# A change to a kernel

A Trainium2 kernel in raw Bass. Each change is traced through the code before it is run; then its result is given, and at the end why.

## The inputs

From the reference program:

~~~python
kernel_name = 'mk_vit_tower_d1_tok_img512_r4_0ab9c4'
~~~

The reference program's inputs, by name, type and shape:

~~~text
x: float32 [128, 3, 224, 224]
L0_tok_W: float32 [128, 2352]
L0_tok_b: float32 [128]
L0_tok_class_token: float32 [1, 128]
L0_tok_pos_embed: float32 [65, 128]
L0_attn_W_c: float32 [256, 128]
L0_ffn_ln_in_g: float32 [128]
L0_ffn_ln_in_b: float32 [128]
L0_ffn_router_w: float32 [128, 16]
L0_ffn_router_b: float32 [16]
L0_ffn_ew1: float32 [16, 128, 512]
L0_ffn_eb1: float32 [16, 512]
L0_ffn_ew2: float32 [16, 512, 128]
L0_ffn_eb2: float32 [16, 128]
L0_ffn_sw1: float32 [128, 256]
L0_ffn_sb1: float32 [256]
L0_ffn_sw2: float32 [256, 128]
L0_ffn_sb2: float32 [128]
L0_ffn_ff_ln_g: float32 [128]
L0_ffn_ff_ln_b: float32 [128]
L0_ffn_ff_w1: float32 [128, 512]
L0_ffn_ff_b1: float32 [512]
L0_ffn_ff_w2: float32 [512, 128]
L0_ffn_ff_b2: float32 [128]
~~~

## The kernel

This version passes the check below. Parts that the changes do not touch are left out, as marked.

~~~python
from contextlib import ExitStack
import numpy as np
import concourse.bass as bass
from concourse import mybir
F32 = mybir.dt.float32
F32R = mybir.dt.float32r
BF16 = mybir.dt.bfloat16
U32 = mybir.dt.uint32
I32 = mybir.dt.int32
ALU = mybir.AluOpType
ACT = mybir.ActivationFunctionType
AX = mybir.AxisListType
P = 128
D = 128
BATCH, CH, IMG, PATCH = 128, 3, 224, 28
NP = IMG // PATCH
SEQ = NP * NP
KROWS = CH * PATCH
# ... lines 19 to 21 left out
GTOK = GT * P
GIMG = GTOK // SEQ
GROUPS = PATCH_TILES // GT
TOKENS = TILES * P
E, DH, DS = 16, 512, 256
EC, SC = DH // P, DS // P
TOPK = 2
TEMP = 0.7
SHARED = 0.25
EPS = 1e-5
EROWS = 256
EH = EROWS // P
CAP = -(-TOKENS // EROWS) * EROWS + EROWS
# ... lines 35 to 44 stand in the diff
V_EB1, V_EB2 = 0, E * EC
V_SB1 = V_EB2 + E
V_SB2 = V_SB1 + SC
V_FB1 = V_SB2 + 1
V_FB2 = V_FB1 + EC
V_LG, V_LB, V_FG, V_FB, V_TB = V_FB2 + 1, V_FB2 + 2, V_FB2 + 3, V_FB2 + 4, V_FB2 + 5
V_END = V_TB + 1
def constants():
    c = np.zeros((P, C_END), np.float32)
    c[:, C_ID:C_ID + P] = np.eye(P)
    row = np.arange(P) % SEQ
    c[:, C_MASK:C_MASK + SEQ] = np.arange(SEQ)[None] < row[:, None]
# ... lines 57 to 64 left out
def build(nc, consts, x, tok_w, tok_b, cls_tok, pos, w_c, ln_g, ln_b, r_w, r_b, ew1, eb1, ew2, eb2,
          sw1, sb1, sw2, sb2, f_g, f_b, fw1, fb1, fw2, fb2, out):
    with ExitStack() as ctx:
        def sb(name, shape, dt=F32):
            return ctx.enter_context(nc.sbuf_tensor(name, shape, dt))
        def sem(name):
            return ctx.enter_context(nc.semaphore(name))
        def dram(name, shape, dt=F32):
            return nc.dram_tensor(name, shape, dt, kind="Internal").ap()
        z_rows = dram("z_rows", [ZROWS, D])
        y_rows = dram("y_rows", [EXPERT_TILES * EROWS, D])
        r_dram = dram("r_dram", [P, TILES, D])
        ht_dram = dram("ht_dram", [P, TILES, P])
        cst = sb("cst", [P, C_END])
        ident = cst[:, C_ID:C_ID + P]
        mask = cst[:, C_MASK:C_MASK + SEQ]
        iota = cst[:, C_IOTA:C_IOTA + E]
        pref = sb("pref", [P, P], BF16)
        ones = sb("ones", [P, P], BF16)
        neghalf = sb("neghalf", [P, 2 * GT])
        spare = sb("spare", [P, 1])
# ... lines 86 to 92 stand in the diff
        hcls = sb("hcls", [P, D])
        vcls = sb("vcls", [P, D])
        pos_all = sb("pos_all", [P, TILES * TOPK])
        w_all = sb("w_all", [P, TILES * TOPK])
        base = sb("base", [P, E])
        XCOLS = GIMG * NP * IMG
        XZ = XCOLS // 4
# ... lines 100 to 106 stand in the diff
            assert carved[0] <= 2 * XCOLS
            return region[:, carved[0] - n:carved[0]]
        W = EC * P
        w1b = [carve(W) for _ in range(4)]
        w2b = [carve(W).rearrange("p (c d) -> p c d", c=EC) for _ in range(4)]
        zin = [carve(EH * D).rearrange("p (h d) -> p h d", h=EH) for _ in range(4)]
        h2T = [carve(EROWS) for _ in range(2)]
        ehT = [carve(EC * EROWS).rearrange("p (c r) -> p c r", c=EC) for _ in range(2)]
        eyT = [carve(EROWS) for _ in range(2)]
        yout = [carve(EH * D).rearrange("p (h d) -> p h d", h=EH) for _ in range(2)]
        sw1_t = carve(DS)
        sw2_t = carve(SC * D).rearrange("p (c d) -> p c d", c=SC)
        fw1_t = carve(DH)
        fw2_t = carve(EC * D).rearrange("p (c d) -> p c d", c=EC)
        gat = [carve(GT * TOPK * D).rearrange("p (t k d) -> p t k d", t=GT, k=TOPK) for _ in range(2)]
        shs = carve(SC * GTOK).rearrange("p (c r) -> p c r", c=SC)
        shF = carve(GTOK)
        moe = carve(GT * D).rearrange("p (t d) -> p t d", t=GT)
        z4 = carve(GT * D).rearrange("p (t d) -> p t d", t=GT)
# ... lines 126 to 129 left out
        r_res = carve(TILES * D)
# ... lines 131 to 133 left out
        xf = sb("xf", [P, SLOTS * 2 * GTOK])
        xpair = [xf[:, u * 2 * GTOK:(u + 1) * 2 * GTOK].rearrange("p (t j) -> p t j", j=2) for u in range(SLOTS)]
# ... lines 136 to 139 left out
        def tm(name):
            return sb(name, [P, GT, D])
# ... lines 142 to 147 left out
        xs = sb("xs", [P, GIMG, SEQ])
# ... lines 149 to 197 left out
        zeros = sb("zeros", [P, EH * D])
        zsrc = zeros[:, :].rearrange("p (h d) -> p h d", h=EH)
        bank = [ctx.enter_context(nc.psum_tensor(f"bank{i}", [P, 512], F32)) for i in range(8)]
        def tiles_of(b, w=D):
            return bank[b][:, 0:GT * w].rearrange("p (t d) -> p t d", t=GT)
        pa = bank[0]
        t1, t2, s_ps, t3 = tiles_of(2), bank[3], tiles_of(1), bank[5]
        c_ps, w_ps, t4, t5 = bank[2], bank[3], tiles_of(4), bank[5]
        l_ps = bank[6][:, 0:GT * E].rearrange("p (t e) -> p t e", t=GT)
        p_ps = bank[7][:, 0:(GT + 1) * E].rearrange("p (t e) -> p t e", t=GT + 1)
        w_laid, pads_zeroed = sem("w_laid"), sem("pads_zeroed")
        ld_id, ld_const, ld_w = sem("ld_id"), sem("ld_const"), sem("ld_w")
        memset_done, dve_setup = sem("memset_done"), sem("dve_setup")
# ... lines 211 to 217 stand in the diff
        var1_ready, rstd1_ready, xh_ready, vp_ready = sem("var1_ready"), sem("rstd1_ready"), sem("xh_ready"), sem("vp_ready")
        t2_done, xT_ready, s_done, smax_ready = sem("t2_done"), sem("xT_ready"), sem("s_done"), sem("smax_ready")
        e_ready, a_ready, t3_done, aT_ready = sem("e_ready"), sem("a_ready"), sem("t3_done"), sem("aT_ready")
        c_done, cT_ready, w_done, th_ready = sem("c_done"), sem("cT_ready"), sem("w_done"), sem("th_ready")
        t4_done, var2_ready, rstd2_ready, z_ready = sem("t4_done"), sem("var2_ready"), sem("rstd2_ready"), sem("z_ready")
        r_ready, t5_done, hT_ready, l_done = sem("r_ready"), sem("t5_done"), sem("hT_ready"), sem("l_done")
        rs_ready = sem("rs_ready")
        gate_ready, gexp_ready, m2_ready, p_done, pos_ready = (
            sem("gate_ready"), sem("gexp_ready"), sem("m2_ready"), sem("p_done"), sem("pos_ready"))
        dve_step = sem("dve_step")
        r_free, hT_free = sem("r_free"), sem("hT_free")
        z_free = [sem(f"z_free{u}") for u in range(2)]
# ... lines 230 to 255 left out
        DVE_STEPS, DVE_STEPS3 = A_STEPS + R_STEPS, 3
        def bc(ap, shape):
            return ap.to_broadcast(shape)
        def groups(eng, first, last, body):
            assert (last - first) % 2 == 0
            with eng.Fori(0, (last - first) // 2) as i:
                for j in range(first, first + 2):
                    body(i * 2 + j, j % 2, i + j // 2)
        def one(body, g):
            body(g, g % 2, g // 2)
        def plain(eng):
            eng.sem_inc(wait_carried, 1)
# ... lines 268 to 274 stand in the diff
            if i >= SLOTS:
                eng.wait_ge(xpair_used, g * PAIRS + (i + 1 - SLOTS))
            elif not (isinstance(g, int) and g == 0):
                eng.wait_ge(xpair_used, (g - 1) * PAIRS + (max(range(i, PAIRS, SLOTS)) + 1))
        def zero_tails(eng, first):
            eng.wait_ge(tail_ready, 1)
            with eng.Fori(0, E // 8) as e:
                rows = [eng.value_load(tail[0:1, bass.ds(e * 4 + (first + n), 1)], min_val=0, max_val=ZROWS - EROWS)
                        for n in range(4)]
                for row in rows:
                    eng.dma_start(z_rows[bass.ds(row, EROWS)].rearrange("(h p) d -> p h d", p=P), zsrc)\
                       .then_inc(tails_zeroed, 16)
        block = ctx.enter_context(nc.Block())
        @block.sync
        def _(sp):
            def load_x(g, k):
                for b in range(GIMG):
                    dst = xb[k][0:KROWS].rearrange("p (b n w) -> p b n w", b=GIMG, n=NP)[:, b]
                    for c in range(CH):
                        src = x[bass.ds(g * GIMG + b, 1), c].rearrange("o (n y) w -> y (o n) w", y=PATCH)
                        sp.dma_start(dst[c:KROWS:CH], src).then_inc(x_loaded[k], 16)
            def reload_x(g, k):
                sp.wait_ge(xpair_used, (g - 1) * PAIRS)
                load_x(g, k)
            def stores(r, k, h, nt=GT):
                tile = r * GT - GT if nt == GT else PATCH_TILES
                sp.wait_ge(hT_ready, r + 1)
                sp.dma_start(ht_dram[:, bass.ds(tile, nt)],
                             hT[:, 0:nt * P].rearrange("p (t c) -> p t c", t=nt)).then_inc(hT_free, 16)
                sp.wait_ge(r_ready, r + 1)
# ... lines 305 to 314 stand in the diff
            def step(g, k, h):
                reload_x(g + 2, k)
                stores(g, k, h)
            reload_x(2, 0)
            stores(0, 0, 0, 1)
            groups(sp, 1, GROUPS - 3, step)
            one(step, GROUPS - 3)
            one(stores, GROUPS - 2)
            one(stores, GROUPS - 1)
            one(stores, GROUPS)
            zero_tails(sp, 0)
            def expert_weights(j, n):
# ... lines 327 to 342 left out
            sp.wait_ge(xpair_used, GROUPS * PAIRS)
            sp.wait_ge(tab_ready, 1)
            expert_weights(0, 0)
            rows = [first_row(j) for j in range(4)]
# ... lines 347 to 350 left out
            expert_rows(0, 0, rows[0])
            for j in range(1, 4):
                expert_rows(j, j, rows[j])
# ... lines 354 to 356 left out
            for dst, src in ((sw1_t, sw1), (sw2_t, sw2.rearrange("(c p) d -> p c d", p=P)), (fw1_t, fw1),
                             (fw2_t, fw2.rearrange("(c p) d -> p c d", p=P))):
                sp.dma_start(dst, src).then_inc(w3_loaded, 16)
# ... lines 360 to 366 left out
            sp.dma_start(r_res[:, PATCH_TILES * D:], r_dram[:, PATCH_TILES]).then_inc(r_loaded, 16)
# ... lines 368 to 374 left out
            def store_out(q, nt=GT):
                sp.wait_ge(out_ready, q + 2)
                res = r_res.rearrange("p (t d) -> p t d", d=D)
                for t in range(nt):
                    if nt == GT:
                        dst = out[bass.ds(q * GIMG + 2 * t, 2), 1:SEQ + 1]
                    else:
                        dst = out[:, 0]
                    sp.dma_start(dst, res[:, bass.ds(q * GT + t, 1)].rearrange("p o d -> p (o d)"))\
# ... lines 384 to 398 left out
        def _(act):
            loads = [(vecs[V_EB1:V_EB2], eb1.rearrange("e (c p) -> (e c) p", p=P)),
                     (vecs[V_EB2:V_SB1], eb2), (vecs[V_SB1:V_SB2], sb1.rearrange("(c p) -> c p", p=P)),
                     (vecs[V_SB2:V_FB1], sb2.unsqueeze(0)), (vecs[V_FB1:V_FB2], fb1.rearrange("(c p) -> c p", p=P)),
                     (vecs[V_FB2:V_LG], fb2.unsqueeze(0)), (vecs[V_LG:V_LB], ln_g.unsqueeze(0)),
                     (vecs[V_LB:V_FG], ln_b.unsqueeze(0)), (vecs[V_FG:V_FB], f_g.unsqueeze(0)),
                     (vecs[V_FB:V_TB], f_b.unsqueeze(0)), (vecs[V_TB:V_END], tok_b.unsqueeze(0)),
                     (pos_t[0:SEQ], pos[1:SEQ + 1]), (pos_t[SEQ:P], pos[1:SEQ + 1]),
                     (hcls[:, :], cls_tok[0].partition_broadcast(P)), (pos0, pos[0].partition_broadcast(P)),
                     (wc[:, :, :], w_c.rearrange("(k f) o -> f k o", k=2)), (rw[:, :], r_w),
                     (rb[:, :], r_b.partition_broadcast(P))]
            assert len(loads) == N_LOADS
# ... lines 411 to 421 stand in the diff
            act.wait_ge(setup_t, 2)
            act.activation(xclsT, bank[7][:, P:2 * P], ACT.Copy).then_inc(xclsT_ready, 1)
# ... lines 424 to 435 stand in the diff
            def take_x(g):
                act.wait_ge(t2_done, g + 1)
                act.activation(xT, t2[:, :], ACT.Copy)
                act.activation(xs[:, :, 0:SEQ - 1], t2[:, :].rearrange("p (i s) -> p i s", s=SEQ)[:, :, 0:SEQ - 1],
                               ACT.Copy).then_inc(xT_ready, 1)
            def take_z(g, k, h, nt=GT):
                if not (isinstance(g, int) and g == 0):
                    act.wait_ge(hT_free, g * 16)
                act.wait_ge(t5_done, g + 1)
                act.activation(hT[:, 0:nt * P], t5[:, 0:nt * P], ACT.Identity, scale=col(V_LG), bias=col(V_LB))\
                   .then_inc(hT_ready, 1)
            def take_r(g, k, h, nt=GT):
                if not (isinstance(g, int) and g == 0):
# ... lines 449 to 459 left out
            def take_a(g):
                act.wait_ge(t3_done, g + 1)
                act.activation(aT[:, :], t3[:, :], ACT.Copy).then_inc(aT_ready, 1)
            def take_c(g):
                act.wait_ge(c_done, g + 1)
                act.activation(cT[:, :], c_ps[:, :], ACT.Copy).then_inc(cT_ready, 1)
            def take_w(g, nt=GT):
                act.wait_ge(w_done, g + 1)
                act.activation(th[:, 0:nt * P], w_ps[:, 0:nt * P], ACT.Tanh, scale=0.5).then_inc(th_ready, 1)
            def body(g, k, h, ahead=2, nt=GT):
                def high(lo, hi):
                    if ahead:
                        copy_act(g + 1, 1 - k, h + k, lo, hi)
# ... lines 473 to 491 stand in the diff
                high_next(2, 3)
                take_w(g + 1)
                high_next(3, 4)
            take_w(0, 1)
            copy_act(0, 0, 0, 0, PAIRS)
            copy_act(1, 1, 0, 0, 1)
            take_patch(0)
            copy_act(1, 1, 0, 1, 4)
            body(0, 0, 0, nt=1)
            groups(act, 1, GROUPS - 3, body)
            one(body, GROUPS - 3)
            body(GROUPS - 2, 0, GROUPS // 2 - 1, ahead=1)
            body(GROUPS - 1, 1, GROUPS // 2 - 1, ahead=0)
# ... lines 505 to 508 left out
            def take_in(j, n):
                act.wait_ge(h2l_ready, j - 1) if n > 1 else None
                act.wait_ge(tin_done, j + 1)
                act.activation(h2T[n % 2], bank[0][:, 0:EROWS], ACT.Identity, scale=col(V_LG), bias=col(V_LB))\
                   .then_inc(h2T_ready, 1)
            def silus(j, n, ahead=True):
                ex = act.value_load(ejc[0:1, bass.ds(j, 1)], min_val=0, max_val=E - 1)
                bias = [cols[:, bass.ds(ex * EC + c, 1)] for c in range(EC)]
                for c in range(EC):
                    if c == 2 and ahead:
                        take_in(j + 1, n + 1)
                    act.wait_ge(up_done, j * EC + c + 1)
                    act.activation(ehT[n % 2][:, c], bank[1 + c][:, 0:EROWS], ACT.Silu, bias=bias[c])\
# ... lines 522 to 532 left out
            for j in range(EXPERT_TILES - 4, EXPERT_TILES):
                silus(j, j, ahead=j + 1 < EXPERT_TILES)
            def silu3(n, b, dst, bias, w):
                act.wait_ge(u_done, n + 1)
                act.activation(dst[:, 0:w], bank[b][:, 0:w], ACT.Silu, bias=bias).then_inc(u_used, 1)
# ... lines 538 to 540 left out
            def sh_out(q, nt=GT):
                act.wait_ge(shd_done, q + 1)
                act.activation(shF[:, 0:nt * P], bank[3][:, 0:nt * P], ACT.Identity, scale=SHARED, bias=sb2q[:, 0:1])\
                   .then_inc(shF_ready, 1)
            def z_in(q, nt=GT):
                act.wait_ge(tz_done, q + 1)
                act.activation(h4T[:, 0:nt * P], bank[5][:, 0:nt * P], ACT.Identity, scale=col(V_FG), bias=col(V_FB))
                act.activation(h4h[:, 0:nt * P], bank[5][:, 0:nt * P], ACT.Identity, scale=col(V_FG), bias=col(V_FB))\
# ... lines 549 to 552 left out
            def ff_out(q, nt=GT):
                act.wait_ge(ffd_done, q + 1)
                act.activation(oF[:, 0:nt * P], bank[4][:, 0:nt * P], ACT.Identity, bias=col(V_FB2)).then_inc(oF_ready, 1)
            def ht_high(q, k, h, nt=GT):
                act.wait_ge(ht_loaded[k], h * 16 + 16)
                act.activation(hth[:, 0:nt * P], ht3[k][:, 0:nt * P], ACT.Copy).then_inc(hth_ready, 1)
# ... lines 559 to 585 left out
        def _(pool):
            pool.memset(neghalf[:, :], -0.5).then_inc(memset_done, 1)
            def rstd(var_ready, n, dst, var, ready):
                pool.wait_ge(var_ready, n)
                pool.tensor_tensor(dst, var, neghalf[:, 0:var.shape[1]], ALU.pow).then_inc(ready, 1)
            pool.wait_ge(memset_done, 2)
            for u in range(2):
                at = E * CAP + u * EROWS
                pool.dma_start(z_rows[at:at + EROWS].rearrange("(h p) d -> p h d", p=P), zsrc).then_inc(z_free[u], 16)
# ... lines 595 to 618 left out
            pool.tensor_tensor(past, past, bc(dsh[:, :].unsqueeze(1), [P, TILES * TOPK, E]), ALU.mult)\
# ... lines 620 to 632 left out
            def gather(q, k, s, nt=GT):
                if s == 0:
                    pool.wait_ge(idx_ready, q + 1)
                if not (isinstance(q, int) and q < 2):
# ... lines 637 to 655 left out
            gather(2, 0, 0)
            step3(0, 0, 0)
            groups(pool, 1, GROUPS - 3, step3)
            step3(GROUPS - 3, 1, GROUPS // 2 - 2, a=1)
            step3(GROUPS - 2, 0, GROUPS // 2 - 1, b=1, a=0)
            step3(GROUPS - 1, 1, GROUPS // 2 - 1, b=0, a=0)
        @block.vector
        def _(dve):
            dve.memset(ones[:, :], 1.0)
            dve.memset(a_bd[:, :, :], 0.0)
            dve.memset(zeros[:, :], 0.0)
            dve.memset(one_e[:, :], 1.0)
# ... lines 668 to 679 stand in the diff
            def link(ins):
                n[0] += 1
                ins.then_inc(dve_setup, 1)
            def settle():
                dve.wait_ge(dve_setup, n[0])
            link(dve.tensor_copy(pref[:, :], cst[:, C_PREF:C_PREF + P]))
            link(dve.tensor_copy(base[:, :], cst[:, C_BASE:C_BASE + E]))
            link(dve.tensor_tensor(hcls[:, :], hcls[:, :], pos0, ALU.mult))
            settle()
            link(dve.bn_stats(st[:, 0], hcls[:, :]))
            settle()
            link(dve.bn_aggr(mv[:, 0], st[:, 0]))
# ... lines 692 to 701 left out
            def stats(src, nt, st, mv, link, settle):
                for t in range(nt):
                    ins = dve.bn_stats(st[:, t], src(t))
                settle(link(ins))
                plain(dve)
                for t in range(nt):
                    ins = dve.bn_aggr(mv[:, t], st[:, t])
                settle(link(ins))
            def normalise(dst, src, mv, scale, nt):
                for t in range(nt):
                    ins = dve.tensor_scalar(dst[:, t], src[:, t], mv[:, t, 0:1], scale[:, t:t + 1],
                                            ALU.subtract, ALU.mult)
                return ins
            mask3 = bc(mask.unsqueeze(1), [P, GT, SEQ])
            def attend_norm(g, k, link, settle):
# ... lines 717 to 729 stand in the diff
                slot = r * nk - nk if nt == GT else PATCH_TILES * TOPK
                def link(ins):
                    m[0] += 1
                    ins.then_inc(dve_step, 1)
# ... lines 734 to 753 stand in the diff
                src = h[1 - k][:, 0:nt] if nt == GT else hcls[:, :].unsqueeze(1)
                settle(link(dve.scalar_tensor_tensor(out=h2[:, 0:nt], in0=t4[:, 0:nt], scalar=0.5, in1=src,
                                                     op0=ALU.mult, op1=ALU.add)))
                stats(lambda t: h2[:, t], nt, st2, mv2, link, settle)
                dve.tensor_scalar(var2[:, 0:nt], mv2[:, 0:nt, 1], EPS, None, ALU.add)
                dve.tensor_scalar(var2[:, GT:GT + nt], mv2[:, 0:nt, 1], 1.0 + EPS, EPS * EPS, ALU.mult, ALU.add)\
                   .then_inc(var2_ready, 1)
                if attn:
                    dve.wait_ge(s_done, r + 1)
                    for i in range(2):
                        q = slice(i * SEQ, (i + 1) * SEQ)
                        ins = dve.tensor_tensor(s_t[q], s_ps[q, :, q], mask3[q], ALU.mult)
                    settle(link(ins))
# ... lines 767 to 773 stand in the diff
                                             in1=bc(vcls[:, :].unsqueeze(1), [P, GT, D]), op0=ALU.mult,
                                             op1=ALU.add).then_inc(vp_ready, 1)
                    dve.wait_ge(e_ready, r + 1)
                    settle(link(dve.tensor_reduce(sm[:, :], s_t[:, :, :], AX.X, ALU.add)))
                    link(dve.tensor_tensor(s_t[:, :, :], s_t[:, :, :], mask3, ALU.mult))
                    settle(link(dve.reciprocal(rsm[:, :], sm[:, :])))
                    for i in range(2):
# ... lines 781 to 794 stand in the diff
                for t in range(nt):
                    ins = dve.max(m8[:, t], lg[:, t])
                settle(link(ins))
                plain(dve)
                for t in range(nt):
                    ins = dve.max_index(i8[:, t], m8[:, t], lg[:, t])
                i8_step = link(ins)
                top = m8[:, 0:nt, 0:1]
                dve.tensor_tensor(d18[:, 0:nt, 0:E], lg[:, 0:nt], bc(top, [P, nt, E]), ALU.subtract)
                dve.tensor_tensor(d18[:, 0:nt, E:E + TOPK], m8[:, 0:nt, 0:TOPK], bc(top, [P, nt, TOPK]),
                                  ALU.subtract).then_inc(gate_ready, 1)
                settle(i8_step)
                settle(link(dve.tensor_copy(i2[:, 0:nk].rearrange("p (t k) -> p t k", k=TOPK), i8[:, 0:nt, 0:TOPK])))
                settle(link(dve.tensor_tensor(oh[:, 0:nk], bc(iota.unsqueeze(1), [P, nk, E]),
# ... lines 809 to 815 stand in the diff
                base4 = bc(base[:, :].unsqueeze(1), [P, nt, E])
                for s in range(TOPK):
                    ins = dve.tensor_tensor(pp[:, 0:nt, s], p_ps[:, 0:nt], base4, ALU.add)
                pp_step = link(ins)
                settle(gsm_step)
                gsm_step = link(dve.reciprocal(rgsm[:, 0:nt], gsm[:, 0:nt]))
                settle(pp_step)
# ... lines 823 to 829 stand in the diff
                settle(pp_step)
# ... lines 831 to 842 stand in the diff
            body(GROUPS - 2, 0, GROUPS // 2 - 1, ahead=1)
            body(GROUPS - 1, 1, GROUPS // 2 - 1, ahead=0)
            body(GROUPS, 0, GROUPS // 2, attn=False, ahead=0)
            dve.wait_ge(dve_step, GROUPS * DVE_STEPS + R_STEPS)
            dve.tensor_copy(tail[:, :], base[0:1, :]).then_inc(tail_ready, 1)
            n[0] = 0
            def tlink(ins):
                n[0] += 1
                ins.then_inc(tab_step, 1)
                dve.wait_ge(tab_step, n[0])
            ebase = cst[:, C_BASE:C_BASE + E]
            tlink(dve.tensor_tensor(cnt[:, :], base[:, :], ebase, ALU.subtract))
# ... lines 855 to 868 left out
            tlink(dve.tensor_scalar(ejc[:, :], bank[6][0:1, 0:EXPERT_TILES], float(E - 1), None, ALU.min))
            dve.tensor_copy(rowj[:, :], bank[6][0:1, P:P + EXPERT_TILES]).then_inc(tab_ready, 1)
            grid = [P, TILES * TOPK, E]
            dve.tensor_tensor(past, bc(pos_all[:, :].unsqueeze(2), grid), bc(ebase.unsqueeze(1), grid), ALU.is_ge)\
               .then_inc(past_ready, 1)
            dve.wait_ge(tab_ready, 1)
            def down_bias(j, n):
# ... lines 876 to 878 left out
                dve.tensor_scalar(eyT[n % 2], bank[5 + n % 2][:, 0:EROWS], bias, None, ALU.add).then_inc(eyT_ready, 1)
            def rows_out(j, n, h_):
                if n > 1:
                    dve.wait_ge(y_free[n % 2], h_ * 16)
                dve.wait_ge(tout_done, j + 1)
                dve.tensor_copy(yout[n % 2], bank[7][:, 0:EROWS].rearrange("p (h d) -> p h d", h=EH)).then_inc(yout_ready, 1)
# ... lines 885 to 896 left out
            def step2(j, n, q=0):
                static = isinstance(j, int)
# ... lines 899 to 915 left out
            for w, high, low in ((fw1_t, fw1h, fw1l), (sw1_t, sw1h, sw1l)):
                tlink(dve.tensor_copy(high, w))
                dve.tensor_tensor(low, w, high, ALU.subtract).then_inc(fw_parts, 1)
# ... lines 919 to 932 left out
            def mix0(q, k, h_, nt=GT):
                dve.wait_ge(gathered[0][k], h_ * (16 * GT) + 16 * nt)
                dve.wait_ge(tsh_done, q + 1)
                if not (isinstance(q, int) and q == 0):
                    dve.wait_ge(z4_ready, q)
                add_rows(q, k, 0, nt, mix0_done)
            def step_of(q, at):
                dve.wait_ge(dve_step3, q * DVE_STEPS3 + at)
            def mix1(q, k, h_, nt=GT):
                dve.wait_ge(gathered[1][k], h_ * (16 * GT) + 16 * nt)
# ... lines 943 to 949 left out
            def norm(q, nt=GT):
# ... lines 951 to 957 left out
                res = r_res[:, bass.ds(q * GTOK, nt * D)].rearrange("p (t d) -> p t d", t=nt)
# ... lines 959 to 962 left out
            def z_out(q, nt=GT):
                dve.wait_ge(rstd4_ready, q + 1)
                if not (isinstance(q, int) and q == 0):
# ... lines 966 to 968 left out
            def out3(q, nt=GT):
                dve.wait_ge(tout3_done, q + 1)
                res = r_res[:, bass.ds(q * GTOK, nt * D)].rearrange("p (t d) -> p t d", t=nt)
# ... lines 972 to 975 left out
            def step3(q, k, h_, out=GT, m1=GT, m2=GT, m3=GT, sh3=GT):
# ... lines 977 to 986 left out
                if m2:
                    mix0(q + 2, k, h_ + 1, m2)
                    mix1(q + 2, k, h_ + 1, m2)
# ... lines 990 to 1007 left out
            mix0(1, 1, 0)
            mix1(1, 1, 0)
            mix_stats(1)
            step3(0, 0, 0, out=0)
            groups(dve, 1, GROUPS - 3, step3)
            step3(GROUPS - 3, 1, GROUPS // 2 - 2, m3=1, sh3=1)
            step3(GROUPS - 2, 0, GROUPS // 2 - 1, m2=1, m3=0, sh3=0)
            step3(GROUPS - 1, 1, GROUPS // 2 - 1, m1=1, m2=0, m3=0, sh3=0)
            step3(GROUPS, 0, GROUPS // 2, m1=0, m2=0, m3=0, sh3=0)
            out3(GROUPS, 1)
        @block.tensor
# ... lines 1019 to 1040 stand in the diff
                    ins = pe.transpose(dst(t), src(t), ident)
                ins.then_inc(done, 1)
            def scores(g):
                pe.wait_ge(xT_ready, g + 1)
                for t in range(GT):
                    ins = pe.matmul(s_ps[:, t], xT[:, t * P:(t + 1) * P],
                                    xs[:, 2 * t:2 * t + 2].rearrange("p i s -> p (i s)"), start=True, stop=True)
                ins.then_inc(s_done, 1)
            def context(g):
                pe.wait_ge(vp_ready, g + 1)
                pe.wait_ge(aT_ready, g + 1)
                for t in range(GT):
# ... lines 1053 to 1077 left out
            def body(g, k, h, ahead=True, nt=GT):
                def patches(lo, hi):
                    if ahead:
                        patch(g + 1, lo, hi)
                pe.wait_ge(hF_ready, g + 1)
                transposes(lambda t: t1[:, t], lambda t: hF[:, t * P:(t + 1) * P], GT, t1_done)
                patches(0, 1)
                t_th(g, nt)
                patches(1, 3)
                pe.wait_ge(xh_ready, g + 1)
                transposes(lambda t: t2[:, t * P:(t + 1) * P], lambda t: xh[:, t], GT, t2_done)
                patches(3, 4)
                scores(g)
                patches(4, 7)
                pe.wait_ge(a_ready, g + 1)
                transposes(lambda t: t3[:, t * P:(t + 1) * P], lambda t: a_bd[:, t], GT, t3_done)
                patches(7, 8)
                context(g)
# ... lines 1096 to 1104 stand in the diff
            pe.wait_ge(ld_const, 16 * N_LOADS)
            pe.transpose(bank[7][:, 0:V_END], vecs, ident[0:V_END, 0:V_END]).then_inc(setup_t, 1)
            pe.wait_ge(cols_ready, 1)
# ... lines 1108 to 1114 stand in the diff
            patch(0, 0, PAIRS)
            body(0, 0, 0, nt=1)
            groups(pe, 1, GROUPS - 1, body)
            body(GROUPS - 1, 1, GROUPS // 2 - 1, ahead=False)
            t_th(GROUPS)
            t_zz(GROUPS, 0)
            gates(GROUPS, 0)
            ranks(GROUPS)
            pe.wait_ge(ejt_ready, 1)
            for c in range(2):
                ins = pe.transpose(bank[6][0:1, c * P:(c + 1) * P], ejt[:, c:c + 1], ident)
            ins.then_inc(tej_done, 1)
            def t_in(j, n, h):
# ... lines 1128 to 1130 left out
                for i in range(EH):
                    ins = pe.transpose(bank[0][:, i * P:(i + 1) * P], zin[n % 4][:, i], ident)
                ins.then_inc(tin_done, 1)
            def t_out(j, n):
# ... lines 1135 to 1137 left out
                for i in range(EH):
                    ins = pe.transpose(bank[7][:, i * P:(i + 1) * P], eyT[n % 2][:, i * P:(i + 1) * P], ident)
                ins.then_inc(tout_done, 1)
            def up(j, n, h):
# ... lines 1142 to 1144 left out
                for c in range(EC):
                    if n > 0:
                        pe.wait_ge(eh_ready, j * EC + (c + 1 - EC))
                    for i, (w, v) in enumerate(terms):
                        ins = pe.matmul(bank[1 + c][:, 0:EROWS], w[n % 2][:, c * P:(c + 1) * P], v[n % 2],
                                        start=i == 0, stop=i == len(terms) - 1)
                    ins.then_inc(up_done, 1)
            def down(j, n, h):
                pe.wait_ge(w2_loaded[n % 4], h * 16 + 16)
                for c in range(EC):
                    pe.wait_ge(eh_ready, j * EC + c + 1)
                    ins = pe.matmul(bank[5 + n % 2][:, 0:EROWS], w2b[n % 4][:, c], ehT[n % 2][:, c],
                                    start=c == 0, stop=c == EC - 1)
                ins.then_inc(down_done, 1)
            def step2(j, n, h, first=0):
                if not (isinstance(j, int) and j + 1 >= EXPERT_TILES):
                    t_in(j + 1, n + 1, h + (n % 4 + 1) // 4)
                if not (isinstance(j, int) and j >= EXPERT_TILES):
                    up(j, n, h)
                if n - 2 >= first:
                    t_out(j - 2, n - 2)
                if n - 1 >= first and not (isinstance(j, int) and j > EXPERT_TILES):
# ... lines 1167 to 1175 left out
            def in_parts(dst, c, terms, nt):
                for i, (w, v) in enumerate(terms):
                    ins = pe.matmul(dst, w[:, c * P:(c + 1) * P], v[:, 0:nt * P], start=i == 0, stop=i == len(terms) - 1)
                ins.then_inc(u_done, 1)
            def sh_up(q, n, nt=GT):
                pe.wait_ge(htl_ready, q + 1)
                for c in range(SC):
                    if not (isinstance(n, int) and n + c < 3):
                        pe.wait_ge(u_used, n + c - 2)
                    in_parts(bank[(4 + c) % 3][:, 0:nt * P], c, ((sw1h, hth), (sw1h, htl), (sw1l, hth)), nt)
            def sh_down(q, n, nt=GT):
                pe.wait_ge(u_used, n)
                for c in range(SC):
                    ins = pe.matmul(bank[3][:, 0:nt * P], sw2_t[:, c], shs[:, c, 0:nt * P], start=c == 0, stop=c == SC - 1)
                ins.then_inc(shd_done, 1)
            def t_sh(q, nt=GT):
                pe.wait_ge(shF_ready, q + 1)
                transposes(lambda t: bank[6][:, t * P:(t + 1) * P], lambda t: shF[:, t * P:(t + 1) * P], nt, tsh_done)
            def t_z(q, nt=GT):
                pe.wait_ge(z4_ready, q + 1)
                transposes(lambda t: bank[5][:, t * P:(t + 1) * P], lambda t: z4[:, t], nt, tz_done)
            def ff_up(q, n, nt=GT):
                pe.wait_ge(h4l_ready, q + 1)
                for c in range(EC):
                    if c > 1:
                        pe.wait_ge(u_used, n + (c - 3))
                    in_parts(bank[FF_BANK[c]][:, 0:nt * P], c, ((fw1h, h4h), (fw1h, h4l), (fw1l, h4h)), nt)
            def ff_down(q, n, nt, sh2, z1):
                for c in range(EC):
                    pe.wait_ge(u_used, n + c + 1)
                    ins = pe.matmul(bank[4][:, 0:nt * P], fw2_t[:, c], ffs[:, c, 0:nt * P], start=c == 0, stop=c == EC - 1)
# ... lines 1207 to 1212 left out
            def t_out3(q, nt=GT):
                pe.wait_ge(oF_ready, q + 1)
                pe.wait_ge(out_ready, q + 1)
                transposes(lambda t: bank[7][:, t * P:(t + 1) * P], lambda t: oF[:, t * P:(t + 1) * P], nt, tout3_done)
# ... lines 1217 to 1248 left out
def kernel(**inputs):
# ... lines 1250 to 1257 left out
    for name, a in arrays.items():
        args.append(nc.dram_tensor(name, a.shape, _mybir.dt.from_np(a.dtype), kind="ExternalInput").ap())
    out = nc.dram_tensor("out_0", (BATCH, SEQ + 1, D), _mybir.dt.float32, kind="ExternalOutput").ap()
# ... lines 1261 to 1263 left out
~~~

## The check

Each version is built for the chip and then run in the instruction-level simulator with its race detector on. The run must end, and the outputs must be finite and agree with the reference within bounds. A version can fail by a data race, a semaphore race, a deadlock, NaN or inf, wrong values, a read of memory that it has not written, or a refusal by the build. The simulator fills memory that was never written with NaN and refuses most reads of bytes that still belong to an earlier tile.

## Change 1, to the kernel above

~~~diff
--- before.py
+++ after.py
@@ -35,10 +35,14 @@
 EXPERT_TILES = (TOKENS * TOPK + E * (EROWS - 1)) // EROWS
 SPARE_TILES = EXPERT_TILES - TOKENS * TOPK // EROWS
 ZROWS = E * CAP + SPARE_TILES * EROWS
-PAIRS = PATCH // 2
+MAIN = 21
+BLOCKS = ((0, 32), (32, 64), (64, KROWS))
+EXTRA = PATCH - MAIN
+W_TILES = -(-MAIN // 4)
+FOURTH = 96
+assert MAIN == len(BLOCKS) * EXTRA
+PAIRS = -(-MAIN // 2)
 SLOTS = 5
-BY_DVE = (2,5,8,11,)
-BY_ACT = tuple(i for i in range(PAIRS) if i not in BY_DVE)
 N_LOADS = 18
 C_ID, C_MASK, C_CLS, C_KEEP, C_IOTA, C_PREF, C_BASE, C_TILE = 0, 128, 192, 193, 194, 210, 338, 354
 C_END = C_TILE + 1
@@ -86,7 +90,7 @@
         cols = sb("cols", [P, V_END])
         sb2q = sb("sb2q", [P, 1])
         pos_t = sb("pos_t", [P, D])
-        wp = sb("wp", [P, PATCH, D])
+        wp = sb("wp", [P, MAIN, D])
         wc = sb("wc", [P, 2, D])
         rw = sb("rw", [P, E])
         rb = sb("rb", [P, E])
@@ -100,7 +104,8 @@
         region = sb("region", [P, 2 * XCOLS])
         xb = [region[:, u * XCOLS:(u + 1) * XCOLS] for u in range(2)]
         wnat = region[:, XCOLS:XCOLS + CH * PATCH * PATCH].rearrange("h (c y x) -> h c y x", c=CH, y=PATCH)
-        wlaid = region[:, XCOLS + CH * PATCH * PATCH:XCOLS + 2 * CH * PATCH * PATCH].rearrange("h (y c x) -> h y c x", c=CH, x=PATCH)
+        wlaid = region[:, XCOLS + CH * PATCH * PATCH:XCOLS + CH * PATCH * PATCH + P * MAIN]\
+            .rearrange("h (r s) -> h r s", s=MAIN)
         carved = [0]
         def carve(n):
             carved[0] += n
@@ -211,7 +216,8 @@
         cls_var, cls_rstd, xcls_ready = sem("cls_var"), sem("cls_rstd"), sem("xcls_ready")
         setup_t, wp_t = sem("setup_t"), sem("wp_t")
         cols_ready, xclsT_ready = sem("cols_ready"), sem("xclsT_ready")
-        xact_ready, xdve_ready, xpair_used = sem("xact_ready"), sem("xdve_ready"), sem("xpair_used")
+        xact_ready, block_moved, xpair_used = sem("xact_ready"), sem("block_moved"), sem("xpair_used")
+        gap_zeroed = sem("gap_zeroed")
         wp_ready = sem("wp_ready")
         x_loaded = [sem(f"x_loaded{u}") for u in range(2)]
         hF_ready, t1_done, h_ready = sem("hF_ready"), sem("t1_done"), sem("h_ready")
@@ -268,7 +274,11 @@
         def col(n):
             return cols[:, n:n + 1]
         def pixels(k, i):
-            return xb[k][0:KROWS].rearrange("p (t x) -> p t x", x=PATCH)[:, :, 2 * i:2 * i + 2]
+            return xb[k].rearrange("p (t x) -> p t x", x=PATCH)[:, :, 2 * i:2 * i + 2]
+        def block_parts(k, n):
+            lo, hi = BLOCKS[n]
+            buf = xb[k].rearrange("p (t x) -> p t x", x=PATCH)
+            return buf[FOURTH:FOURTH + hi - lo, :, n * EXTRA:(n + 1) * EXTRA], buf[lo:hi, :, MAIN:PATCH]
         def pair_of(i):
             return xpair[i % SLOTS]
         def wait_slot(eng, g, i):
@@ -305,10 +315,17 @@
                 sp.dma_start(r_dram[:, bass.ds(tile, nt)], rr[:, 0:nt]).then_inc(r_free, 16)
             sp.dma_start(cst[:, :], consts).then_inc(ld_id, 16)
             sp.dma_start(wnat, tok_w.rearrange("h (c y x) -> h c y x", c=CH, y=PATCH)).then_inc(ld_w, 16)
+            def zero_gaps(k):
+                for lo, hi in ((KROWS, FOURTH), (FOURTH + BLOCKS[-1][1] - BLOCKS[-1][0], P)):
+                    n = zeros.shape[1]
+                    dst = xb[k][lo:hi].rearrange("p (r c) -> p r c", c=n)
+                    sp.dma_start(dst, zeros[lo:hi, :].unsqueeze(1).to_broadcast([hi - lo, XCOLS // n, n])).then_inc(gap_zeroed, 16)
             load_x(0, 0)
-            sp.wait_ge(wp_t, PATCH // 4)
+            sp.wait_ge(memset_done, 2)
+            zero_gaps(0)
+            sp.wait_ge(wp_t, W_TILES)
+            zero_gaps(1)
             load_x(1, 1)
-            sp.wait_ge(memset_done, 2)
             for s in range(2, SPARE_TILES):
                 at = E * CAP + s * EROWS
                 sp.dma_start(z_rows[at:at + EROWS].rearrange("(h p) d -> p h d", p=P), zsrc).then_inc(spare_zeroed, 16)
@@ -411,11 +428,13 @@
             for dst, src in loads:
                 act.dma_start(dst, src).then_inc(ld_const, 16)
             act.wait_ge(ld_w, 16)
-            act.activation(wlaid[:, :, CH - 1], wnat[:, CH - 1], ACT.Copy).then_inc(w_laid, 1)
-            act.wait_ge(pads_zeroed, 2)
-            for b in range(PATCH // 4):
+            act.wait_ge(pads_zeroed, 1)
+            for c in range(1, CH):
+                act.activation(wlaid[:, c:KROWS:CH], wnat[:, c, :, 0:MAIN], ACT.Copy).then_inc(w_laid, 1)
+            for b in range(W_TILES):
+                n = min(4, MAIN - 4 * b)
                 act.wait_ge(wp_t, b + 1)
-                act.activation(wp[0:KROWS, 4 * b:4 * b + 4].rearrange("p x h -> p (x h)"), bank[b][0:KROWS, :], ACT.Copy)\
+                act.activation(wp[:, 4 * b:4 * b + n].rearrange("p x h -> p (x h)"), bank[b][:, 0:n * P], ACT.Copy)\
                    .then_inc(wp_ready, 1)
             act.wait_ge(setup_t, 1)
             act.activation(cols[:, :], bank[7][:, 0:V_END], ACT.Copy).then_inc(cols_ready, 1)
@@ -424,12 +443,14 @@
             act.activation(xs[:, :, SEQ - 1], bank[7][:, P:P + GIMG], ACT.Copy)
             act.wait_ge(cols_ready, 1)
             def copy_act(g, k, h, lo, hi):
-                if lo == 0:
-                    act.wait_ge(x_loaded[k], h * (16 * GIMG * CH) + 16 * GIMG * CH)
                 for i in range(lo, hi):
-                    if i in BY_ACT:
-                        wait_slot(act, g, i)
-                        act.activation(pair_of(i)[0:KROWS], pixels(k, i), ACT.Copy).then_inc(xact_ready, 1)
+                    if i == 0:
+                        act.wait_ge(gap_zeroed, 32 * (k + 1))
+                    for n in range(len(BLOCKS)):
+                        if 2 * i <= n * EXTRA < 2 * i + 2:
+                            act.wait_ge(block_moved, g * len(BLOCKS) + (n + 1))
+                    wait_slot(act, g, i)
+                    act.activation(pair_of(i), pixels(k, i), ACT.Copy).then_inc(xact_ready, 1)
             def take_patch(g):
                 act.wait_ge(xpair_used, g * PAIRS + PAIRS)
                 act.activation(hF[:, :], pa[:, :], ACT.Identity, bias=col(V_TB)).then_inc(hF_ready, 1)
@@ -473,19 +494,17 @@
                 def high_next(lo, hi):
                     if ahead > 1:
                         copy_act(g + 2, k, h + 1, lo, hi)
-                high(4, 7)
+                high(4, 6)
                 take_x(g)
-                high(7, 9)
+                high(6, 8)
                 take_s(g)
-                high(9, 10)
+                high(8, 10)
                 take_a(g)
-                high(10, 11)
+                high(10, PAIRS)
                 take_c(g)
                 take_z(g, k, h, nt)
-                high(11, 12)
                 take_r(g, k, h, nt)
                 route_b(g, nt)
-                high(12, 14)
                 high_next(0, 2)
                 if ahead:
                     take_patch(g + 1)
@@ -668,12 +687,18 @@
             for buf in (var1, var2):
                 dve.memset(buf[:, :], 1.0)
             dve.memset(rstd2[:, :], 1.0).then_inc(memset_done, 1)
-            for buf in (wp[64:P], xf[64:P]):
-                dve.memset(buf, 0.0).then_inc(pads_zeroed, 1)
-            dve.wait_ge(pads_zeroed, 2)
+            dve.memset(wlaid, 0.0).then_inc(pads_zeroed, 1)
+            dve.wait_ge(pads_zeroed, 1)
             dve.wait_ge(ld_w, 16)
-            for c in range(CH - 1):
-                dve.tensor_copy(wlaid[:, :, c], wnat[:, c]).then_inc(w_laid, 1)
+            dve.tensor_copy(wlaid[:, 0:KROWS:CH], wnat[:, 0, :, 0:MAIN]).then_inc(w_laid, 1)
+            for j, (lo, hi) in enumerate(BLOCKS):
+                for c in range(CH):
+                    first = lo + (c - lo) % CH
+                    rows = len(range(first, hi, CH))
+                    y = (first - c) // CH
+                    at = FOURTH + first - lo
+                    dve.tensor_copy(wlaid[:, at:at + CH * (rows - 1) + 1:CH, j * EXTRA:(j + 1) * EXTRA],
+                                    wnat[:, c, y:y + rows, MAIN:PATCH]).then_inc(w_laid, 1)
             dve.wait_ge(ld_id, 16)
             dve.wait_ge(ld_const, 16 * N_LOADS)
             n = [0]
@@ -717,13 +742,11 @@
                 dve.wait_ge(h_ready, g + 1)
                 stats(lambda t: h[k][:, t], GT, st, mv, link, settle)
                 dve.tensor_scalar(var1[:, :], mv[:, :, 1], EPS, None, ALU.add).then_inc(var1_ready, 1)
-            def copy_dve(g, k, h, lo, hi):
-                for i in range(lo, hi):
-                    if i in BY_DVE:
-                        if i == BY_DVE[0]:
-                            dve.wait_ge(x_loaded[k], h * (16 * GIMG * CH) + 16 * GIMG * CH)
-                        wait_slot(dve, g, i)
-                        dve.tensor_copy(pair_of(i)[0:KROWS], pixels(k, i)).then_inc(xdve_ready, 1)
+            def move_block(g, k, h, n):
+                if n == 0:
+                    dve.wait_ge(x_loaded[k], h * (16 * GIMG * CH) + 16 * GIMG * CH)
+                dst, src = block_parts(k, n)
+                dve.tensor_copy(dst, src).then_inc(block_moved, 1)
             def body(r, k, h_, nt=GT, attn=True, ahead=2):
                 m = [0]
                 nk = nt * TOPK
@@ -734,20 +757,21 @@
                     return m[0]
                 def settle(n):
                     dve.wait_ge(dve_step, r * DVE_STEPS + n)
-                def low(lo, hi):
+                def move(n):
                     if ahead:
-                        copy_dve(r + 1, 1 - k, h_ + k, lo, hi)
+                        move_block(r + 1, 1 - k, h_ + k, n)
+                def move_next(n):
+                    if ahead > 1:
+                        move_block(r + 2, k, h_ + 1, n)
                 if attn:
                     dve.wait_ge(t1_done, r + 1)
                     dve.tensor_tensor(h[k][:, :, :], t1, bc(pos_t[:, :].unsqueeze(1), [P, GT, D]), ALU.mult)\
                        .then_inc(h_ready, 1)
                     attend_norm(r, k, link, settle)
-                low(3, 4)
-                low(4, 5)
                 if attn:
                     dve.wait_ge(rstd1_ready, r + 1)
                     normalise(xh, h[k], mv, rstd1, GT).then_inc(xh_ready, 1)
-                low(5, 6)
+                move(2)
                 dve.wait_ge(t4_done, r + 1)
                 if not (isinstance(r, int) and r == 0):
                     dve.wait_ge(r_ready, r)
@@ -767,7 +791,6 @@
                     settle(link(dve.tensor_reduce(mx[:, :], s_t[:, :, :], AX.X, ALU.max)))
                     dve.tensor_tensor(s_t[:, :, :], s_t[:, :, :], bc(mx[:, :].unsqueeze(2), [P, GT, SEQ]),
                                       ALU.subtract).then_inc(smax_ready, 1)
-                low(6, 7)
                 if attn:
                     dve.wait_ge(xh_ready, r + 1)
                     dve.scalar_tensor_tensor(out=vp[:, :, :], in0=xh[:, :, :], scalar=cst[:, C_KEEP:C_KEEP + 1],
@@ -781,14 +804,12 @@
                         q = slice(i * SEQ, (i + 1) * SEQ)
                         ins = dve.tensor_tensor(a_bd[q, :, q], s_t[q], bc(rsm[q, :].unsqueeze(2), [SEQ, GT, SEQ]), ALU.mult)
                     ins.then_inc(a_ready, 1)
-                low(7, 8)
                 dve.wait_ge(rstd2_ready, r + 1)
                 dve.wait_ge(z_free[k], h_ * (16 * TOPK * GT) + 16 - (0 if k == 1 or nt == 1 else 16 * TOPK * (GT - 1)))
                 normalise(z[k], h2, mv2, rstd2[:, GT:2 * GT], nt).then_inc(z_ready, 1)
                 link(dve.tensor_scalar(rs1[:, 0:nt], rstd2[:, 0:nt], 1.0, None, ALU.add))
                 settle(link(dve.tensor_tensor(rs2[:, 0:nt], mv2[:, 0:nt, 0], rstd2[:, 0:nt], ALU.mult)))
                 dve.tensor_scalar(rs2[:, 0:nt], rs2[:, 0:nt], -1.0, 0.5, ALU.mult, ALU.add).then_inc(rs_ready, 1)
-                low(8, 10)
                 dve.wait_ge(l_done, r + 1)
                 settle(link(dve.tensor_tensor(lg[:, 0:nt], l_ps[:, 0:nt], bc(rb[:, :].unsqueeze(1), [P, nt, E]), ALU.add)))
                 plain(dve)
@@ -809,7 +830,6 @@
                                               bc(i2[:, 0:nk].unsqueeze(2), [P, nk, E]), ALU.is_equal)))
                 oh4 = oh[:, 0:nk].rearrange("p (t k) e -> p t k e", k=TOPK)
                 dve.tensor_tensor(m2[:, 0:nt], oh4[:, :, 0], oh4[:, :, 1], ALU.add).then_inc(m2_ready, 1)
-                low(10, 12)
                 dve.wait_ge(gexp_ready, r + 1)
                 gsm_step = link(dve.tensor_reduce(gsm[:, 0:nt], d18[:, 0:nt, 0:E], AX.X, ALU.add))
                 dve.wait_ge(p_done, r + 1)
@@ -823,7 +843,7 @@
                 link(dve.tensor_tensor(base[:, :], base[:, :], p_ps[:, nt], ALU.add))
                 pk = pp[:, 0:nt].rearrange("p t k e -> p (t k) e")
                 pp_step = link(dve.tensor_tensor(pk, pk, oh[:, 0:nk], ALU.mult))
-                low(12, 13)
+                move_next(0)
                 settle(gsm_step)
                 w_out = w_all[:, bass.ds(slot, nk)].rearrange("p (t k) -> p t k", k=TOPK)
                 dve.tensor_tensor(w_out, d18[:, 0:nt, E:E + TOPK], bc(rgsm[:, 0:nt].unsqueeze(2), [P, nt, TOPK]), ALU.mult)
@@ -831,12 +851,12 @@
                 settle(link(dve.tensor_reduce(posf[:, 0:nk], pk, AX.X, ALU.add)))
                 dve.tensor_copy(pos_all[:, bass.ds(slot, nk)], posf[:, 0:nk])
                 dve.tensor_copy(posg[k][:, 0:nk], posf[:, 0:nk]).then_inc(pos_ready, 1)
-                low(13, 14)
-                if ahead > 1:
-                    copy_dve(r + 2, k, h_ + 1, 0, 3)
+                move_next(1)
                 assert m[0] == A_STEPS * attn + R_STEPS, m[0]
-            copy_dve(0, 0, 0, 0, PAIRS)
-            copy_dve(1, 1, 0, 0, 3)
+            for j in range(len(BLOCKS)):
+                move_block(0, 0, 0, j)
+            for j in range(2):
+                move_block(1, 1, 0, j)
             body(0, 0, 0, nt=1)
             groups(dve, 1, GROUPS - 3, body)
             one(body, GROUPS - 3)
@@ -1019,22 +1039,17 @@
         def _(pe):
             pe.wait_ge(ld_id, 16)
             pe.wait_ge(memset_done, 2)
-            pe.wait_ge(w_laid, CH)
-            for px in range(PATCH):
-                ins = pe.transpose(bank[px // 4][0:KROWS, (px % 4) * P:(px % 4 + 1) * P],
-                                   wlaid[:, :, :, px].rearrange("h y c -> h (y c)"), ident)
-                if px % 4 == 3:
+            pe.wait_ge(w_laid, CH + CH * len(BLOCKS))
+            for s in range(MAIN):
+                ins = pe.transpose(bank[s // 4][:, (s % 4) * P:(s % 4 + 1) * P], wlaid[:, :, s], ident)
+                if s % 4 == 3 or s == MAIN - 1:
                     ins.then_inc(wp_t, 1)
             WARM = 3
             def patch(g, lo, hi):
                 for i in range(lo, hi):
-                    if i in BY_ACT:
-                        pe.wait_ge(xact_ready, g * len(BY_ACT) + (BY_ACT.index(i) + 1))
-                    else:
-                        pe.wait_ge(xdve_ready, g * len(BY_DVE) + (BY_DVE.index(i) + 1))
-                    for j in range(2):
-                        px = 2 * i + j
-                        ins = pe.matmul(pa[:, :], wp[:, px], pair_of(i)[:, :, j], start=px == 0, stop=px == PATCH - 1)
+                    pe.wait_ge(xact_ready, g * PAIRS + (i + 1))
+                    for s in range(2 * i, min(2 * i + 2, MAIN)):
+                        ins = pe.matmul(pa[:, :], wp[:, s], pair_of(i)[:, :, s % 2], start=s == 0, stop=s == MAIN - 1)
                     ins.then_inc(xpair_used, 1)
             def transposes(dst, src, nt, done):
                 for t in range(nt):
@@ -1096,9 +1111,8 @@
                 t_zz(g, k, nt)
                 patches(8, 9)
                 gates(g, k, nt)
-                patches(9, 11)
+                patches(9, PAIRS)
                 ranks(g, nt)
-                patches(11, PAIRS)
                 pe.matmul(w_ps[:, :], wc[:, 1], xT[:, :], start=True, stop=False)
                 pe.wait_ge(cT_ready, g + 1)
                 pe.matmul(w_ps[:, :], wc[:, 0], cT[:, :], start=False, stop=True).then_inc(w_done, 1)
@@ -1108,7 +1122,7 @@
             pe.wait_ge(xcls_ready, 1)
             pe.transpose(bank[7][:, P:2 * P], xcls, ident).then_inc(setup_t, 1)
             pe.wait_ge(xclsT_ready, 1)
-            pe.wait_ge(wp_ready, PATCH // 4)
+            pe.wait_ge(wp_ready, W_TILES)
             pe.matmul(w_ps[:, 0:P], wc[:, 1], xclsT, start=True, stop=True).then_inc(w_done, 1)
             for _ in range(WARM):
                 pe.matmul(bank[1][:, :], a_bd[:, 0], a_bd[:, :].rearrange("p t d -> p (t d)"), start=True, stop=True)
~~~

### Trace

1. The diff, hunk by hunk.
- Constants: MAIN 21, EXTRA 7, BLOCKS (0,32),(32,64),(64,84), W_TILES 6, FOURTH 96, PAIRS 11. BY_DVE and BY_ACT go.
- `wp` shrinks to 21 slices; `wlaid` becomes [128, 128, 21] in the upper half of `region`.
- Semaphores: `xdve_ready` goes; `block_moved` and `gap_zeroed` come.
- `pixels` reads all 128 partitions. `block_parts` gives the destination at partitions 96 and up and the source in columns 21:28.
- SP: `zero_gaps(k)` zeroes partitions 84:96 and 116:128 of `xb[k]`.
- ACT: weight layout, evacuation of six banks, and all pair copies.
- DVE: memset of `wlaid`, ten weight copies, and `move_block` in place of `copy_dve`.
- PE: 21 weight transposes, and patch matmuls over 128 rows.

2. Weight layout. `w_laid` gets 2 increments from ACT (c = 1, 2), 1 from DVE (c = 0) and 9 from the block loop. PE waits for `CH + CH * len(BLOCKS)` = 12, which is the whole total. Block 1, c = 0: first = 32 + (0-32)%3 = 33, rows = len(range(33,64,3)) = 11, y = 11, at = 97. Rows 97, 100, ..., 127 then carry layout rows 33, 36, ..., 63, matching source partition 33 going to 97. Block 2, c = 0: first = 66, rows 6, y 22, at 98, last 113. The slice counts agree.

3. Does anything leave `wlaid` rows 84:96 or 116:128 undefined? `dve.memset(wlaid, 0.0)` fills all 2688 columns, and both writers wait on `pads_zeroed` 1. `wlaid` ends at 2352 + 2688 = 5040 columns of the upper half, inside 14336. This closes, and `wp` is written on all 128 partitions by the evacuation.

4. Weight banks. s = 0..20 uses banks 0..5; `wp_t` rises at s = 3, 7, 11, 15, 19, 20, six times. The last ACT trip has n = min(4, 1) = 1 and reads 128 columns. `wp_ready` reaches 6 and PE waits for 6. Counts close.

5. Patch counts. ACT increments `xact_ready` 11 times a group. PE waits for g*11 + i + 1, first 1, last of group 0 11, middle of group 1 17. The last pair i = 10 has only s = 20, with stop at s = 20; `xpair_used` still rises once. `high` covers 4:6, 6:8, 8:10, 10:11, and the next group's 0:4 come from `high_next`. PE covers 9:11 after gates. Every pair is covered once.

6. Reuse of `xb[k]`. `reload_x(g, k)` waits for `xpair_used` (g-1)*11, so every pair of group g-2 has been copied and used. `move_block` n = 0 waits for the full 384 more on `x_loaded[k]`, and the later moves follow in DVE order. The move for group g into partitions 96:128 comes after the reload, hence after the old reads. ACT waits for `block_moved` g*3 + n + 1: n = 0 at i = 0, n = 1 (column 7) at i = 3, n = 2 (column 14) at i = 7. The steady state is ordered.

7. Is the one-time zeroing ordered against the first moves? SP issues, in this order, `load_x(0, 0)`, `sp.wait_ge(memset_done, 2)`, `zero_gaps(0)`. The second range there is (96 + 20, 128) = 116:128 over all 14336 columns, since the destination is `xb[k][lo:hi]` viewed as 56 pieces of 256. DVE runs `move_block(0, 0, 0, 0)`, whose only wait is `dve.wait_ge(x_loaded[k], ...)` for 8*3*16 = 384. Its destination is `buf[96:128, :, 0:7]`, which includes partitions 116:128. Block 1 writes the same partitions in columns 7:14.

8. What could order those two writers? `x_loaded[0]` is raised only by the 24 load DMAs, which are issued before the zeroing DMAs. `gap_zeroed` is waited on in one place, `act.wait_ge(gap_zeroed, 32 * (k + 1))` in `copy_act`. That puts ACT behind both writers but neither writer behind the other. The name is new in this change, so omitted unchanged lines cannot wait on it. The earlier DVE setup waits concern `ld_id`, `ld_const` and setup steps, none of which is raised by these DMAs. So partitions 116:128, columns 0:14 of each patch have two unordered writers. A late zero would wipe pixels of rows 20:32 and 52:64.

9. Buffer 1. `zero_gaps(1)` is issued before `load_x(1, 1)`, and DVE waits for `x_loaded[1]`. Queue order might seem to cover this. The Trainium skill's page on DMA bandwidth and descriptors says two DMAs on one queue are not ordered in completion and only the completion semaphore is. Whether the same hazard stands here is left open. The `wp_t` 6 wait does keep zeroing behind the reads of `wlaid` and, through `w_laid`, of `wnat`.

10. The `gap_zeroed` counts. Each call raises 32. Group 0 waits for 32 while `zero_gaps(1)` can already be in flight: SP gates it only on `wp_t` 6, which PE reaches before ACT gets to `copy_act(0, ...)`. The count 32 may then be composed of increments from both pairs. The same skill page warns that DMAs in flight sharing a semaphore can satisfy a threshold early. This is a second fault, a semaphore race.

11. Reads by the last pair. `pixels(k, 10)` reads columns 20:22 on all partitions. Column 21 on partitions 96:116 has no writer: the moves write columns 0:21, the zeroing leaves 96:116 alone, and the loads write 0:84. In `xb[0]` that is unwritten memory, copied into the second half of the pair. PE uses only s = 20, so the output is spared, but the ACT read still touches never-written bytes. This is a third fault, reached only at pair 10.

12. Operands. Moves start at partitions 0, 32, 64 and land at 96 with 32, 32 and 20 rows, one SBUF input each. The zero source is written by a DVE memset before the one that raises `memset_done`. Space falls, since `wp` loses 7*128*4 = 3584 bytes. Nothing printed suggests a build refusal, and every count is reachable, so no deadlock shows.

13. Weighing. The unordered pair of step 7 exists on every schedule and is met at the first move, as soon as x is loaded. The mixed count of step 10 is met when ACT's wait for 32 is released, close in time. The unwritten read of step 11 comes after ACT has passed those waits and reached the last pair. The forecast is a data race between the SP zeroing DMA and the first DVE block move, with the semaphore race as the nearest alternative.

Verdict before the run: it fails with a data race (chance of passing: 4 in 100).

### Result

The version failed with a data race.

~~~text
RaceCondition: Single-core race (core 0)
WRITE(region) without proper synchronization with prior op WRITE(region) that updates gap_zeroed to 32, but this WRITE only waited on gap_zeroed >= 0. The prior op is SDMA packets on HWDGE queue of SP (qSPDynamicHW) engines 0,1,2,3,4,5,6,7,8,9,10,11 (#27 on engine 0).
Prior Instruction I-80 :  SP DMACopy out=[dt.float32@region_set+3325952:[[28672, 12], [256, 56], [1, 256]]] in=[dt.float32@zeros_set+29696:[[256, 12], [0, 56], [1, 256]]] queue=qSPDynamicHW mode=Copy oob_is_err=True cce_op=AluOpType.bypass single_packet=False ant_dge_precooked=False  update:S[gap_zeroed]+=16
Current Instruction I-3110 : DVE TensorCopy wait:S[x_loaded0]>=384 out=[dt.float32@region_set+2752512:[[28672, 32], [28, 512], [1, 7]]] in=[dt.float32@region_set+21:[[28672, 32], [28, 512], [1, 7]]]  update:S[block_moved]++1
~~~

## Trying a fix

Steps 7 and 8 found it: prior I-80 is `zero_gaps(0)`'s 12-partition DMA at 116:128, current I-3110 the first DVE move, waiting only for `x_loaded0` 384. DVE needs `gap_zeroed`; step 10's shared count needs the two zeroings ordered, and step 11's unwritten column 21 needs partitions 96:116 zeroed.

~~~diff
--- before.py
+++ after.py
@@ -317,5 +317,5 @@
             sp.dma_start(wnat, tok_w.rearrange("h (c y x) -> h c y x", c=CH, y=PATCH)).then_inc(ld_w, 16)
             def zero_gaps(k):
-                for lo, hi in ((KROWS, FOURTH), (FOURTH + BLOCKS[-1][1] - BLOCKS[-1][0], P)):
+                for lo, hi in ((KROWS, P),):
                     n = zeros.shape[1]
                     dst = xb[k][lo:hi].rearrange("p (r c) -> p r c", c=n)
@@ -325,4 +325,5 @@
             zero_gaps(0)
             sp.wait_ge(wp_t, W_TILES)
+            sp.wait_ge(gap_zeroed, 16)
             zero_gaps(1)
             load_x(1, 1)
@@ -446,5 +447,5 @@
                 for i in range(lo, hi):
                     if i == 0:
-                        act.wait_ge(gap_zeroed, 32 * (k + 1))
+                        act.wait_ge(gap_zeroed, 16 * (k + 1))
                     for n in range(len(BLOCKS)):
                         if 2 * i <= n * EXTRA < 2 * i + 2:
@@ -854,6 +855,8 @@
                 move_next(1)
                 assert m[0] == A_STEPS * attn + R_STEPS, m[0]
+            dve.wait_ge(gap_zeroed, 16)
             for j in range(len(BLOCKS)):
                 move_block(0, 0, 0, j)
+            dve.wait_ge(gap_zeroed, 32)
             for j in range(2):
                 move_block(1, 1, 0, j)
~~~

One DMA per buffer now zeroes partitions 84:128, so column 21 is defined. SP issues the second only after the first has raised `gap_zeroed` to 16, and DVE waits for 16 and 32 before the first moves into each buffer. The total is 32, so ACT's waits of 16 and 32 are reachable. The second zeroing depends only on weight setup, which precedes every move, so no cycle appears. The remaining risk is a later fault the first race hid. Chance of passing: 83 in 100.

The patched version passed the check.

The run confirms that the patched version passes the check; it was not run on a chip. The patch cures the race by making DVE, the second writer, wait for the fills. It keeps the block moves. It gives up the overlap of the two fills: `load_x(1, 1)` is now issued after the first fill has landed. ACT's own `gap_zeroed` wait is now redundant behind `block_moved`. The try said that the second zeroing depends only on weight setup; by its own diff it also waits for the first fill, and neither of these depends on a block move, so there is still no cycle. No run tested the hunks for the shared count or for column 21 alone.

## Why change 1 failed

The rule comes from the message, and the Trainium skill's DMA page agrees: a DMA's data is known to have landed when its own completion semaphore has its full count; the count of DMAs issued before it, here `x_loaded[0]`, does not show it.

Before the change no printed line wrote partitions 84:128 of `xb[k]` as pixels or zeros. The pads were in `wp` and `xf`, which DVE cleared itself and waited for on `pads_zeroed`.

A chip could be harmed too: a zero landing late would wipe moved pixels of partitions 20:32 or 52:64 (not run).

The trace in hindsight. Steps 7 and 8 decided it and hold: they found the zeroing DMA, the shared partitions and the only DVE wait.

Step 9's doubt about buffer 1 was not run alone; the patched version's DVE wait for 32 covers that buffer. Step 10's mixed count was not run either. The patched version lacks it, because SP issues the second fill only after `gap_zeroed` has reached 16. Step 11's read of column 21 on partitions 96:116 was not reached; in the patched version the fill writes those bytes before ACT reads them. The first result settles only the buffer 0 pair.

To carry over. When a one-time zero fill by DMA shares partitions with a later engine write, check that the second writer, and not only the final reader, is ordered behind the fill's full completion count, by its own wait or through another engine's. Where two fills in flight share a semaphore, check that no wait stops at a count that a mix of their increments can reach.
